# A change to a kernel

A Trainium2 kernel in Tile. Each change is traced through the code before it is run; then its result is given, and at the end why.

## The inputs

From the reference program:

~~~python
kernel_name = 'mk_gnn_preln_d1_gnn_r8_fca230'
_drawn_inputs = setup_inputs
def setup_inputs(seed: int=0):
    np.random.seed(seed)
    _w = jnp.asarray
    def _rec_inputs():
        import jax
        import jax.numpy as jnp
        _gk = jax.random.key(seed)
        x = -0.000202 + 1 * jax.random.normal(jax.random.fold_in(_gk, 1), (6250, 64), jnp.float32)
        _s = jax.random.randint(jax.random.fold_in(_gk, 2), (100000,), 0, 6250, jnp.int32)
        _d = jax.random.randint(jax.random.fold_in(_gk, 3), (100000,), 0, 6250, jnp.int32)
        _loop = jnp.arange(6250, dtype=jnp.int32)
        src = jnp.concatenate([_s, _d, _loop])
        dst = jnp.concatenate([_d, _s, _loop])
        _o = jnp.argsort(dst, stable=True)
        src = src[_o]
        dst = dst[_o]
        edge_attr_64 = -5.16925e-05 + 1.00005 * jax.random.normal(jax.random.fold_in(_gk, 11), (206250, 64), jnp.float32)
        return (x, src, dst, edge_attr_64)
    x, src, dst, edge_attr_64 = _rec_inputs()
    def _L0_gnn_setup():
        import jax, jax.numpy as jnp
        import numpy as np
        N_NODES = 12500
        N_EDGES = 200000
        D = 64
        key = jax.random.key(seed)
        ks = jax.random.split(key, 7)
        x = jax.random.normal(ks[0], (N_NODES, D), dtype=jnp.float32)
        edge_index = jax.random.randint(ks[1], (2, N_EDGES), 0, N_NODES, dtype=jnp.int64)
        edge_attr = jax.random.normal(ks[2], (N_EDGES, D), dtype=jnp.float32)
        s = 1.0 / np.sqrt(D)
        W1 = jax.random.normal(ks[3], (D, D), dtype=jnp.float32) * s
        b1 = jnp.zeros((D,), dtype=jnp.float32)
        W2 = jax.random.normal(ks[4], (D, D), dtype=jnp.float32) * s
        b2 = jnp.zeros((D,), dtype=jnp.float32)
        return {'x': x, 'edge_index': edge_index, 'edge_attr': edge_attr, 'W1': W1, 'b1': b1, 'W2': W2, 'b2': b2}
    _L0_gnn_all = _L0_gnn_setup()
    _L0_gnn_in = {k: v for k, v in _L0_gnn_all.items() if k in ('W1', 'b1', 'W2', 'b2')}
    del _L0_gnn_all
    return {'x': x, 'src': src, 'dst': dst, 'edge_attr_64': edge_attr_64, 'L0_gnn_W1': _L0_gnn_in['W1'], 'L0_gnn_b1': _L0_gnn_in['b1'], 'L0_gnn_W2': _L0_gnn_in['W2'], 'L0_gnn_b2': _L0_gnn_in['b2']}
def setup_inputs(seed=0):
    import zlib
    import numpy as np
    out = dict(_drawn_inputs(seed))
    spreads = {'L0_gnn_b1': (0.0, 0.8), 'L0_gnn_b2': (0.0, 0.8)}
    factors = {}
    for name, (base, spread) in spreads.items():
        noise = np.random.default_rng([zlib.crc32(name.encode()), seed]).standard_normal(out[name].shape)
        drawn = base * np.exp(spread * noise) if base else spread * noise
        out[name] = jnp.asarray(drawn.astype(out[name].dtype))
    for name, factor in factors.items():
        out[name] = (out[name] * factor).astype(out[name].dtype)
    return out
~~~

## The kernel

This version passes the check below.

~~~python
from contextlib import ExitStack
import concourse.bass as bass
import concourse.tile as tile
from concourse import mybir
from concourse.bass import ds
from concourse.masks import make_identity
from concourse._compat import with_exitstack
F32 = mybir.dt.float32
I32 = mybir.dt.int32
I16 = mybir.dt.int16
BF16 = mybir.dt.bfloat16
F16 = mybir.dt.float16
AF = mybir.ActivationFunctionType
ALU = mybir.AluOpType
AX = mybir.AxisListType
DVE = mybir.EngineType.DVE
N, E, D = 6250, 206250, 64
P = 128
G = 8
GE = P * G
NG = E // GE
TE = E - NG * GE
TP, TG = 71, 6
assert TP * TG == TE
TJ = 3
TD = TJ * P - (TE - P)
C = NG * G
CT = TJ + 1
W = 48
WB = 512
R = 4
NB = N // (P * R)
TN = N - NB * P * R
XC = 3
EPS = 1e-5
LOOK = 9
AHEAD = 6
LAG = 2
AB = 4
SB, BB, BN = 10, 5, 125
KB = SB * BB
PART = BB * BN
EVEN, ODD = 4, 2
T = EVEN + ODD
K0, K1 = 2, NG // 2
KS = K1 - K0
ROUND = 1.5 * 2 ** 23
BIAS = 4096
RV = 16
RAW = 4
READY = [min(NG, -(-E * P * R * (c + 1) // (N * GE)) + 1) for c in range(NB)]
@with_exitstack
def kernel_body(
    ctx: ExitStack,
    tc: tile.TileContext,
    x: bass.AP,
    src_main: bass.AP,
    src_tail: bass.AP,
    dst_main: bass.AP,
    dst_tail: bass.AP,
    edge_attr: bass.AP,
    w1: bass.AP,
    b1: bass.AP,
    w2: bass.AP,
    b2: bass.AP,
    out: bass.AP,
):
    nc = tc.nc
    ctx.enter_context(tc.manual_schedule())
    const = ctx.enter_context(tc.tile_pool(name="const", bufs=1))
    edge = ctx.enter_context(tc.tile_pool(name="edge", bufs=LOOK))
    work = ctx.enter_context(tc.tile_pool(name="work", bufs=2))
    dram = ctx.enter_context(tc.tile_pool(name="dram", bufs=1, space=bass.MemoryType.DRAM))
    psum = ctx.enter_context(tc.tile_pool(name="psum", bufs=2, space=bass.MemoryType.PSUM))
    src_sb = const.tile([P, C + CT], I32, name="src_sb")
    dst_sb = const.tile([P, C + CT], I32, name="dst_sb")
    nc.sync.dma_start(out=src_sb[:, :RAW * G], in_=src_main[:, :RAW * G])
    ln_stack = ExitStack()
    lnp = ln_stack.enter_context(tc.tile_pool(name="ln", bufs=2))
    x_sb = lnp.tile([P, NB + 1, R, D], F32, name="x_sb", bufs=1)
    for c in range(0, NB, XC):
        nc.sync.dma_start(
            out=x_sb[:, c:c + XC].rearrange("p b r d -> p b (r d)"),
            in_=x[c * P * R:(c + XC) * P * R, :].rearrange("(b p r) d -> p b (r d)", p=P, r=R),
        )
    nc.sync.dma_start(out=x_sb[:TN, NB, 0, :], in_=x[NB * P * R:, :])
    nc.scalar.dma_start(out=src_sb[:, RAW * G:C], in_=src_main[:, RAW * G:])
    nc.scalar.dma_start(out=dst_sb[:, :C], in_=dst_main)
    eps_sb = const.tile([P, 1], F32, name="eps_sb")
    nc.vector.memset(eps_sb, EPS)
    warm = const.tile([P, 1], F32, name="warm")
    nc.scalar.activation(warm, eps_sb, AF.Sqrt)
    for t_sb, tail in ((src_sb, src_tail), (dst_sb, dst_tail)):
        flat = tail.rearrange("p j -> (p j)")
        nc.scalar.dma_start(out=t_sb[:, C:C + TJ], in_=flat[:TJ * P].rearrange("(p j) -> p j", j=TJ))
        nc.scalar.dma_start(out=t_sb[:, C + TJ:], in_=flat[TE - P:].rearrange("(p j) -> p j", j=1))
    w1_sb = const.tile([D, D], F32, name="w1_sb")
    w2_sb = const.tile([D, D], F32, name="w2_sb")
    b1_sb = const.tile([D, 1], F32, name="b1_sb")
    b2_sb = const.tile([P, D], F32, name="b2_sb")
    nc.scalar.dma_start(out=w1_sb, in_=w1)
    nc.scalar.dma_start(out=w2_sb, in_=w2)
    nc.scalar.dma_start(out=b1_sb, in_=b1.rearrange("(d o) -> d o", o=1))
    nc.scalar.dma_start(out=b2_sb, in_=b2.rearrange("(o d) -> o d", o=1).to_broadcast([P, D]))
    ident = lnp.tile([P, P], F32, name="ident", bufs=1)
    make_identity(nc, ident)
    slots = const.tile([P, WB], F32, name="slots")
    nc.gpsimd.iota(slots, pattern=[[1, WB]], base=1, channel_multiplier=0,
                   allow_small_or_imprecise_dtypes=True)
    ones = const.tile([P, P], F32, name="ones")
    nc.vector.memset(ones, 1.0)
    wslots = psum.tile([P, P], F32, name="wslots", bufs=1)
    nc.vector.tensor_copy(wslots, slots[:, :P])
    ident_b = const.tile([P, P], BF16, name="ident_b")
    nc.vector.tensor_copy(ident_b, ident)
    ones_b = lnp.tile([P, P], BF16, name="ones_b", bufs=1)
    nc.vector.memset(ones_b, 1.0)
    upper = lnp.tile([P, P], BF16, name="upper", bufs=1)
    nc.gpsimd.affine_select(out=upper, in_=ones_b, compare_op=ALU.is_gt, fill=0.0, base=0,
                            pattern=[[1, P]], channel_multiplier=-1)
    ids = const.tile([P, SB], F32, name="ids")
    nc.gpsimd.iota(ids, pattern=[[P, SB]], base=BIAS, channel_multiplier=1,
                   allow_small_or_imprecise_dtypes=True)
    hp = const.tile([P, KB, 3, D], BF16, name="hp")
    nc.vector.memset(hp[:, KB - 1], 0.0)
    h_rows = dram.tile([N, D], F32, name="h_rows")
    z = const.tile([D, N + W], F32, name="z")
    nc.vector.memset(z[:, N:], 0.0)
    def attr_load(ea, g):
        if g < NG:
            nc.sync.dma_start(out=ea.rearrange("p j d -> p (j d)"),
                              in_=edge_attr[g * GE:(g + 1) * GE, :].rearrange("(p j) d -> p (j d)", j=G))
        else:
            nc.sync.dma_start(out=ea[:, :TJ].rearrange("p j d -> p (j d)"),
                              in_=edge_attr[C * P:(C + TJ) * P, :].rearrange("(p j) d -> p (j d)", j=TJ))
            nc.sync.dma_start(out=ea[:, TJ, :], in_=edge_attr[E - P:, :])
    def gather(xg, idx, n, rows):
        for j in range(n):
            nc.gpsimd.indirect_dma_start(
                out=xg[:, j, :], out_offset=None, in_=rows[:, :],
                in_offset=bass.IndirectOffsetOnAxis(ap=idx[:, j:j + 1], axis=0))
    def pool_cols(g):
        if g == NG:
            return CT
        return G - (ODD if g % 2 else EVEN) if K0 <= g // 2 < K1 else G
    def load(g):
        ea = edge.tile([P, G, D], F32, name="ea")
        attr_load(ea, g)
        xg = edge.tile([P, G, D], F32, name="xg")
        gather(xg, src_sb[:, cols_of(g)], pool_cols(g), x if g < RAW else h_rows)
        return ea, xg
    def cols_of(g):
        return slice(g * G, g * G + (G if g < NG else CT))
    loaded = [load(g) for g in range(RAW)]
    def ln_head(c):
        xv, p, n = ((x_sb[:, c:c + XC].rearrange("p b r d -> p (b r) d"), P, XC * R) if c < NB
                    else (x_sb[:TN, NB, 0:1, :], TN, 1))
        s = lnp.tile([P, XC * R], F32, name="ln_s")
        nc.vector.tensor_reduce(s[:p, :n], xv, AX.X, ALU.add)
        nc.vector.tensor_scalar_mul(s[:p, :n], s[:p, :n], 1.0 / D)
        xc = lnp.tile([P, XC * R, D], F32, name="ln_xc")
        nc.vector.tensor_tensor(xc[:p, :n], xv, s[:p, :n].unsqueeze(2).to_broadcast([p, n, D]), ALU.subtract)
        sq = lnp.tile([P, XC * R, D], F32, name="ln_sq")
        nc.scalar.activation(sq[:p, :n], xc[:p, :n], AF.Square)
        return c, xc, sq, p, n
    def ln_rows(c, xc, sq, p, n):
        v = lnp.tile([P, XC * R], F32, name="ln_v")
        nc.vector.tensor_reduce(v[:p, :n], sq[:p, :n], AX.X, ALU.add)
        nc.scalar.activation(v[:p, :n], v[:p, :n], AF.Sqrt, bias=eps_sb[:p], scale=1.0 / D)
        nc.vector.reciprocal(v[:p, :n], v[:p, :n])
        h = lnp.tile([P, XC * R, D], F32, name="ln_h", bufs=3)
        nc.vector.scalar_tensor_tensor(h[:p, :n], xc[:p, :n], 0.0,
                                       v[:p, :n].unsqueeze(2).to_broadcast([p, n, D]),
                                       op0=ALU.max, op1=ALU.mult)
        if c < NB:
            nc.sync.dma_start(
                out=h_rows[c * P * R:(c + XC) * P * R, :].rearrange("(b p r) d -> p b (r d)", p=P, r=R),
                in_=h.rearrange("p (b r) d -> p b (r d)", r=R),
            )
        else:
            nc.sync.dma_start(out=h_rows[NB * P * R:, :], in_=h[:TN, 0, :])
        return c, h
    def ln_turn(c, h):
        for b in range(XC if c < NB else 1):
            pt = psum.tile([D, R, P], F32, name="rows", bufs=2)
            n0 = (c + b) * P * R
            if c < NB:
                for r in range(R):
                    nc.tensor.transpose(pt[:, r, :], h[:, b * R + r, :], ident)
                nc.scalar.copy(z[:, n0:n0 + P * R].rearrange("d (p r) -> d r p", r=R), pt)
            else:
                nc.tensor.transpose(pt[:, 0, :TN], h[:TN, 0, :], ident[:TN, :TN])
                nc.scalar.copy(z[:, n0:N], pt[:, 0, :TN])
    part = const.tile([P, KS, T], BF16, name="part")
    node = const.tile([P, KS, T], F16, name="node")
    nodes_of = const.tile([P, BB], F32, name="nodes_of")
    nc.gpsimd.iota(nodes_of, pattern=[[P, BB]], base=1, channel_multiplier=1, allow_small_or_imprecise_dtypes=True)
    place = const.tile([P, KS, T], F32, name="place")
    spot_rows = dram.tile([KS * T, P], BF16, name="spot_rows")
    of_part = const.tile([P, SB], BF16, name="of_part")
    nc.gpsimd.iota(of_part, pattern=[[1, SB]], base=0, channel_multiplier=0, allow_small_or_imprecise_dtypes=True)
    fits = const.tile([P, KS, T], F32, name="fits")
    def of_sets(t_sb, even):
        v = t_sb[:, K0 * 2 * G:K1 * 2 * G].rearrange("p (k j) -> p k j", j=2 * G)
        return v[:, :, G - EVEN:G] if even else v[:, :, 2 * G - ODD:]
    def whole(out, a, by):
        nc.vector.tensor_scalar(out, a, 1.0 / by, 0.5 / by - 0.5, op0=ALU.mult, op1=ALU.add)
        nc.vector.tensor_scalar(out, out, ROUND, ROUND, op0=ALU.add, op1=ALU.subtract)
    def ranks(pool):
        src_f = pool.tile([P, KS, T], F32, name="src_f")
        nc.vector.tensor_copy(src_f[:, :, :EVEN], of_sets(src_sb, True))
        nc.vector.tensor_copy(src_f[:, :, EVEN:], of_sets(src_sb, False))
        pt = pool.tile([P, KS, T], F32, name="pt")
        whole(pt, src_f, PART)
        nc.vector.scalar_tensor_tensor(src_f, pt, float(-PART), src_f, op0=ALU.mult, op1=ALU.add)
        yield
        mine = pool.tile([P, SB, KS, T], BF16, name="mine")
        for m in range(SB):
            nc.vector.tensor_scalar(mine[:, m], pt, float(m), None, op0=ALU.is_equal)
        yield
        block = pool.tile([P, KS, T], F32, name="block")
        whole(block, src_f, BN)
        nc.vector.scalar_tensor_tensor(src_f, block, float(P - BN), src_f, op0=ALU.mult, op1=ALU.add)
        nc.vector.tensor_scalar(node, src_f, 1.0, None, op0=ALU.add)
        nc.vector.tensor_copy(part, pt)
        yield
        where = pool.tile([P, KS, T], F32, name="where")
        for m in range(SB):
            for k in (0, KS // 2):
                ks = slice(k, k + KS // 2)
                before = psum.tile([P, KS // 2, T], F32, name="pick", bufs=2)
                nc.tensor.matmul(before, upper, mine[:, m, ks], start=True, stop=False)
                for d in range(1, T):
                    nc.tensor.matmul(before[:, :, d:], ones_b, mine[:, m, ks, :T - d], start=False, stop=(d == T - 1))
                if m == 0:
                    nc.vector.tensor_tensor(where[:, ks], before, mine[:, m, ks], ALU.mult)
                else:
                    here = pool.tile([P, KS // 2, T], F32, name="here", bufs=2)
                    nc.vector.scalar_tensor_tensor(here, before, float(m * P), mine[:, m, ks], op0=ALU.add, op1=ALU.mult)
                    nc.vector.tensor_tensor(where[:, ks], where[:, ks], here, ALU.add)
            if m >= 2:
                yield
        nc.vector.scalar_tensor_tensor(place, pt, float(-P), where, op0=ALU.mult, op1=ALU.add)
        nc.vector.tensor_scalar(fits, place, float(P), None, op0=ALU.is_lt)
        nc.vector.scalar_tensor_tensor(place, place, 1.0, fits, op0=ALU.add, op1=ALU.mult)
    def combine(xg, ea, n):
        nc.vector.tensor_tensor(xg[:, :n], xg[:, :n], ea[:, :n], ALU.add)
        msg = work.tile([P, G, D], F32, name="msg", bufs=3)
        nc.scalar.activation(msg[:, :n], xg[:, :n], AF.Relu)
        return msg
    left = const.tile([P, C + CT], I16, name="left")
    flag = const.tile([1, 1], I32, name="flag")
    def find_left():
        nc.vector.tensor_scalar(left, slot, 1.0, None, op0=ALU.is_lt)
        nc.vector.scalar_tensor_tensor(left, slot, float(W), left, op0=ALU.is_gt, op1=ALU.add)
        nc.vector.scalar_tensor_tensor(left, dst_sb, 1.0, left, op0=ALU.add, op1=ALU.mult)
        nc.vector.memset(left[:TD, C + TJ:], 0.0)
        most = const.tile([P, 1], F32, name="most")
        nc.vector.tensor_reduce(most, left, AX.X, ALU.max)
        pf = psum.tile([P, R * D], F32, name="rows", bufs=2)
        nc.tensor.matmul(pf[0:1, 0:1], most, ones[:, 0:1], start=True, stop=True)
        done = const.tile([1, NG + 1], F32, name="done")
        for c in range(-1, NB):
            to = READY[c + 1] + 1 if c + 1 < NB else NG + 1
            fr = READY[c] + 1 if c >= 0 else 0
            if fr < to:
                nc.vector.memset(done[:, fr:to], float(P * R * (c + 1)))
        nc.vector.tensor_tensor(done, base, done, ALU.is_lt)
        late = const.tile([1, 1], F32, name="late")
        nc.vector.tensor_reduce(late, done, AX.X, ALU.max)
        nc.vector.tensor_tensor(flag, late, pf[0:1, 0:1], ALU.add)
    starts = {}
    def window_start(g):
        if g % RV == 0:
            n = min(RV, NG + 1 - g)
            _, vals = nc.values_load_multi_w_load_instructions(
                dst_sb[0:1, g * G:(g + n - 1) * G + 1:G], engines=(DVE,), min_val=0, max_val=N - 1,
                skip_runtime_bounds_check_because="dst holds numbers of nodes")
            for k, v in enumerate(vals):
                starts[g + k] = v
        return starts.pop(g)
    holds, masks, backs, sources, spots, found, picked, halves = {}, {}, {}, {}, {}, {}, {}, {}
    def hold(k):
        oh = hot.tile([P, T, P], F16, name="holds")
        nc.vector.tensor_tensor(oh, place[:, k - K0].unsqueeze(2).to_broadcast([P, T, P]),
                                wslots.unsqueeze(1).to_broadcast([P, T, P]), ALU.is_equal)
        holds[k] = oh
    def mask(k):
        at = hot.tile([P, T, SB], F16, name="at", bufs=1)
        nc.vector.tensor_tensor(at, part[:, k - K0].unsqueeze(2).to_broadcast([P, T, SB]),
                                of_part.unsqueeze(1).to_broadcast([P, T, SB]), ALU.is_equal)
        mk = hot.tile([P, T, SB], F16, name="mask")
        nc.vector.tensor_tensor(mk, at, node[:, k - K0].unsqueeze(2).to_broadcast([P, T, SB]), ALU.mult)
        masks[k] = mk
    def source(k):
        oh, mk = holds.pop(k), masks.pop(k)
        ps = psum.tile([SB, P], F32, name="rows", bufs=2)
        for t in range(T):
            nc.tensor.matmul(ps, mk[:, t, :], oh[:, t, :], start=(t == 0), stop=(t == T - 1))
        col = hot.tile([SB, P], I16, name="source")
        nc.scalar.copy(col, ps)
        line = dram.tile([SB, P], I16, name="source_row", bufs=3)
        nc.sync.dma_start(out=line, in_=col)
        sources[k] = hot.tile([P, SB * P], I16, name="sources")
        nc.sync.dma_start(out=sources[k], in_=line.rearrange("(o m) s -> o (m s)", o=1).to_broadcast([P, SB * P]))
    def spot(k):
        spots[k] = hot.tile([P, T * P], BF16, name="spots")
        nc.sync.dma_start(out=spots[k], in_=spot_rows[(k - K0) * T:(k - K0 + 1) * T, :]
                          .rearrange("(o t) s -> o (t s)", o=1).to_broadcast([P, T * P]))
    def find(k):
        row = sources.pop(k)
        found[k] = hot.tile([P, BB, SB, P], BF16, name="found")
        for b in range(BB):
            nc.vector.tensor_scalar(found[k][:BN, b].rearrange("p m s -> p (m s)"), row[:BN], nodes_of[:BN, b:b + 1], None,
                                    op0=ALU.is_equal)
    def back(k):
        row = spots.pop(k).bitcast(I16)
        backs[k] = hot.tile([P, SB, T, P], BF16, name="backs")
        for m in range(SB):
            nc.vector.tensor_scalar(backs[k][:, m].rearrange("p t s -> p (t s)"), row, ids[:, m:m + 1], None,
                                    op0=ALU.is_equal)
    def slots_of(k, m, n):
        ps = psum.tile([P, 2, 3 * D], F32, name="rows", bufs=2)
        for i in range(n):
            for b in range(BB):
                nc.tensor.matmul(ps[:, i], found[k][:BN, b, m + i, :],
                                 hp[:BN, (m + i) * BB + b].rearrange("p t d -> p (t d)"),
                                 start=(b == 0), stop=(b == BB - 1))
        if m == 0:
            picked[k] = hot.tile([P, SB, 3 * D], BF16, name="picked")
        halves[k, m] = ps[:, :n]
    def slots_out(k, m, n):
        nc.scalar.copy(picked[k][:, m:m + n], halves.pop((k, m)))
    def room(g):
        m = pool_cols(g) if g < NG else G
        _, _, ea, pks = taken[g]
        for i in range(0, G - m, 2):
            n = min(2, G - m - i)
            pk = psum.tile([P, 2, 4, D], F32, name="pick", bufs=2)
            nc.scalar.copy(pk[:, :n, 3], ea[:, m + i:m + i + n])
            pks.append((pk, i, n))
    def pick(g):
        k, t0 = g // 2, EVEN if g % 2 else 0
        for pk, i, n in taken[g][3]:
            for u in range(n):
                for m in range(SB):
                    nc.tensor.matmul(pk[:, u, :3].rearrange("p t d -> p (t d)"), backs[k][:, m, t0 + i + u, :],
                                     picked[k][:, m], start=(m == 0), stop=(m == SB - 1))
    def norm_edges(xg):
        s = work.tile([P, G], F32, name="raw_s")
        nc.vector.tensor_reduce(s, xg, AX.X, ALU.add)
        nc.vector.tensor_scalar_mul(s, s, 1.0 / D)
        nc.vector.tensor_tensor(xg, xg, s.unsqueeze(2).to_broadcast([P, G, D]), ALU.subtract)
        sq = work.tile([P, G, D], F32, name="msg", bufs=3)
        nc.scalar.activation(sq, xg, AF.Square)
        next(steps, None)
        v = work.tile([P, G], F32, name="raw_v")
        nc.vector.tensor_reduce(v, sq, AX.X, ALU.add)
        nc.scalar.activation(v, v, AF.Sqrt, bias=eps_sb, scale=1.0 / D)
        next(steps, None)
        nc.vector.reciprocal(v, v)
        nc.vector.scalar_tensor_tensor(xg, xg, 0.0, v.unsqueeze(2).to_broadcast([P, G, D]),
                                       op0=ALU.max, op1=ALU.mult)
    aggs, hots, taken, msgs, banks = {}, {}, {}, {}, []
    def sum_into_z(g):
        at = window_start(g)
        nc.vector.tensor_tensor(z[:, ds(at, W)], z[:, ds(at, W)], aggs.pop(g), ALU.add)
    def one_hot(g):
        n = G if g < NG else CT
        oh = work.tile([P, G, W], F32, name="oh")
        nc.vector.tensor_tensor(
            oh[:, :n], slot[:, cols_of(g)].unsqueeze(2).to_broadcast([P, n, W]),
            wslots[:, :W].unsqueeze(1).to_broadcast([P, n, W]), ALU.is_equal)
        hots[g] = oh
    def enter(g):
        if g <= NG and g not in taken:
            ea, xg = loaded[g] if g < RAW else load(g)
            taken[g] = [None, xg, ea, []]
    def take(g):
        if g <= NG:
            enter(g)
            n = pool_cols(g)
            full = psum.tile([P, G, D], F32, name="full", bufs=2)
            nc.scalar.copy(full[:, :n], taken[g][2][:, :n])
            taken[g][0] = full
    def messages(g):
        n, m = (G, pool_cols(g)) if g < NG else (CT, CT)
        full, xg, _, pks = taken.pop(g)
        if g < RAW:
            norm_edges(xg)
        nc.vector.tensor_tensor(full[:, :m], full[:, :m], xg[:, :m], ALU.add)
        for pk, i, c in pks:
            nc.vector.tensor_reduce(full[:, m + i:m + i + c], pk[:, :c].rearrange("p j t d -> p j d t"),
                                    AX.X, ALU.add)
        msg = work.tile([P, G, D], F32, name="msg", bufs=3)
        nc.scalar.activation(msg[:, :n], full[:, :n], AF.Relu)
        msgs[g] = msg
    def window_sum(g):
        n, oh, msg = G if g < NG else CT, hots.pop(g), msgs.pop(g)
        if g % AB == 0:
            banks.append(psum.tile([D, AB, W], F32, name="agg", bufs=1))
        pa = banks[-1][:, g % AB]
        for j in range(n):
            nc.tensor.matmul(pa, msg[:, j, :], oh[:, j, :], start=(j == 0), stop=(j == n - 1))
        aggs[g] = pa
    def hidden(c):
        n0 = c * P * R
        p, r = (P, R) if c < NB else (TN, 1)
        p1 = psum.tile([D, P * R], F32, name="rows", bufs=2)
        nc.tensor.matmul(p1[:, :p * r], w1_sb, z[:, n0:n0 + p * r], start=True, stop=True)
        xb = work.tile([P, R, D], F32, name="xb")
        nc.sync.dma_start(out=xb[:p, :r].rearrange("p r d -> p (r d)"),
                          in_=x[n0:n0 + p * r, :].rearrange("(p r) d -> p (r d)", r=r))
        h1 = work.tile([D, R, P], F32, name="h1")
        nc.scalar.activation(h1[:, :r, :p], p1[:, :p * r].rearrange("d (p r) -> d r p", r=r), AF.Relu, bias=b1_sb)
        return h1, xb
    def result(c, h1, xb):
        n0 = c * P * R
        p, r = (P, R) if c < NB else (TN, 1)
        p2 = psum.tile([P, R * D], F32, name="rows", bufs=2)
        for k in range(r):
            nc.tensor.matmul(p2[:p, k * D:(k + 1) * D], h1[:, k, :p], w2_sb, start=True, stop=True)
        o = work.tile([P, R, D], F32, name="o")
        nc.scalar.copy(o[:p, :r].rearrange("p r d -> p (r d)"), p2[:p, :r * D])
        return o, xb
    def store(c, o, xb):
        n0 = c * P * R
        p, r = (P, R) if c < NB else (TN, 1)
        nc.vector.tensor_tensor(xb[:p, :r], xb[:p, :r], b2_sb[:p].unsqueeze(1).to_broadcast([p, r, D]), ALU.add)
        nc.vector.tensor_tensor(o[:p, :r], o[:p, :r], xb[:p, :r], ALU.add)
        nc.sync.dma_start(out=out[n0:n0 + p * r, :].rearrange("(p r) d -> p (r d)", r=r),
                          in_=o[:p, :r].rearrange("p r d -> p (r d)"))
    hid, res = {}, {}
    def blocks_behind(g):
        for c in sorted(res):
            store(c, *res.pop(c))
        for c in sorted(hid):
            res[c] = result(c, *hid.pop(c))
        for c in range(NB):
            if READY[c] == g:
                hid[c] = hidden(c)
    def is_set(k):
        return K0 <= k < K1
    def half(g, groups=True, sets=True):
        k, even = g // 2, g % 2 == 0
        now = sets and is_set(k + 1)
        first = (((0, 2),) if even else ((4, 2), (6, 2))) if now else ()
        if groups:
            enter(g + AHEAD)
        for c in first:
            slots_of(k + 1, *c)
        if even and sets:
            if is_set(k + 2):
                source(k + 2)
            if is_set(k + 3):
                spot(k + 3)
        for c in first:
            slots_out(k + 1, *c)
        if groups:
            if g >= LAG:
                sum_into_z(g - LAG)
                blocks_behind(g - LAG)
            messages(g)
        if now and not even:
            slots_of(k + 1, 8, 2)
        if groups:
            take(g + 1)
        if now and not even:
            slots_out(k + 1, 8, 2)
        ahead = sets and g < NG and is_set((g + 1) // 2)
        if ahead:
            room(g + 1)
        if groups and g >= 1:
            window_sum(g - 1)
        if now and even:
            slots_of(k + 1, 2, 2)
            slots_out(k + 1, 2, 2)
        if ahead:
            pick(g + 1)
        if even:
            if now:
                back(k + 1)
            if sets and is_set(k + 3):
                mask(k + 3)
        elif sets:
            if is_set(k + 2):
                find(k + 2)
            if is_set(k + 3):
                hold(k + 3)
        if groups:
            one_hot(g)
        if g == 8:
            find_left()
    heads, rows = [], []
    with tc.tile_pool(name="rank", bufs=1) as rank:
        steps = ranks(rank)
        for c in range(0, NB + 1, XC):
            heads.append(ln_head(c))
            if len(heads) > 1:
                rows.append(ln_rows(*heads[-2]))
                next(steps)
            if len(rows) > 1:
                ln_turn(*rows[-2])
        rows.append(ln_rows(*heads[-1]))
        ln_turn(*rows[-2])
        ln_turn(*rows[-1])
        base = const.tile([1, NG + 1], F32, name="base")
        nc.vector.tensor_copy(base, dst_sb[0:1, 0:C + 1:G])
        pb = psum.tile([P, R * D], F32, name="rows", bufs=2)
        nc.tensor.matmul(pb[:, :NG + 1], ones[0:1, :], base, start=True, stop=True)
        slot = const.tile([P, C + CT], I16, name="slot")
        nc.vector.scalar_tensor_tensor(
            slot[:, :C].rearrange("p (g j) -> p g j", j=G),
            dst_sb[:, :C].rearrange("p (g j) -> p g j", j=G), 1.0,
            pb[:, :NG].unsqueeze(2).to_broadcast([P, NG, G]), op0=ALU.add, op1=ALU.subtract)
        nc.vector.scalar_tensor_tensor(
            slot[:, C:], dst_sb[:, C:], 1.0,
            pb[:, NG:NG + 1].to_broadcast([P, CT]), op0=ALU.add, op1=ALU.subtract)
        nc.vector.memset(slot[:TD, C + TJ:], 0.0)
        for g in range(AHEAD):
            enter(g)
        take(0)
        for g in range(2 * K0):
            half(g, sets=False)
        for _ in steps:
            pass
    ln_stack.close()
    nc.vector.tensor_tensor(of_sets(slot, True), of_sets(slot, True), fits[:, :, :EVEN], ALU.mult)
    nc.vector.tensor_tensor(of_sets(slot, False), of_sets(slot, False), fits[:, :, EVEN:], ALU.mult)
    with tc.tile_pool(name="nodes", bufs=2) as nodes:
        for k, n in ((0, KB // 2), (KB // 2, KB - 1 - KB // 2), (KB - 1, 1)):
            p = min(BN, N - k * BN)
            h = nodes.tile([P, KB // 2, D], F32, name="h_nodes")
            if p == BN:
                nc.sync.dma_start(out=h[:BN, :n], in_=h_rows[k * BN:(k + n) * BN, :].rearrange("(k p) d -> p k d", p=BN))
            else:
                nc.sync.dma_start(out=h[:p, 0, :], in_=h_rows[k * BN:, :])
            nc.scalar.copy(hp[:p, k:k + n, 0, :], h[:p, :n])
            nc.vector.tensor_tensor(h[:p, :n], h[:p, :n], hp[:p, k:k + n, 0, :], ALU.subtract)
            nc.scalar.copy(hp[:p, k:k + n, 1, :], h[:p, :n])
            nc.vector.tensor_tensor(hp[:p, k:k + n, 2, :], h[:p, :n], hp[:p, k:k + n, 1, :], ALU.subtract)
        spot_f = nodes.tile([P, KS, T], F32, name="spot_f", bufs=1)
        nc.vector.scalar_tensor_tensor(spot_f, part, float(P), place, op0=ALU.mult, op1=ALU.add)
        spot_i = nodes.tile([P, KS * T], I16, name="spot_i", bufs=1)
        nc.vector.scalar_tensor_tensor(spot_i, spot_f.rearrange("p k t -> p (k t)"), float(BIAS - 1),
                                       fits.rearrange("p k t -> p (k t)"), op0=ALU.add, op1=ALU.mult)
        for c in range(0, KS * T, P):
            n = min(P, KS * T - c)
            turned = psum.tile([P, P], BF16, name="rows", bufs=2)
            nc.tensor.transpose(turned[:n], spot_i[:, c:c + n].bitcast(BF16), ident_b)
            sp = nodes.tile([P, P], BF16, name="sp")
            nc.scalar.copy(sp[:n], turned[:n])
            nc.sync.dma_start(out=spot_rows[c:c + n, :], in_=sp[:n])
    hot = ctx.enter_context(tc.tile_pool(name="hot", bufs=2))
    spot(K0)
    hold(K0)
    mask(K0)
    for g in range(2 * K0):
        half(g, groups=False)
    for g in range(2 * K0, NG + 1):
        half(g)
    window_sum(NG)
    for g in range(NG + 1 - LAG, NG + 1):
        sum_into_z(g)
        blocks_behind(g)
    blocks_behind(NG + 1)
    blocks_behind(NG + 2)
    store(NB, *result(NB, *hidden(NB)))
    def all_windows(msg, lf, n):
        for w in range(0, N, WB):
            wn = min(WB, N - w)
            lw = work.tile([P, G], F32, name="lw")
            nc.vector.tensor_scalar(lw[:, :n], lf, float(w), None, op0=ALU.subtract)
            pw = psum.tile([D, WB], F32, name="rows", bufs=2)
            for j in range(n):
                ow = work.tile([P, WB], F32, name="ow")
                nc.vector.tensor_scalar(ow[:, :wn], slots[:, :wn], lw[:, j:j + 1], None, op0=ALU.is_equal)
                nc.tensor.matmul(pw[:, :wn], msg[:, j, :], ow[:, :wn], start=(j == 0), stop=(j == n - 1))
            nc.vector.tensor_tensor(z[:, w:w + wn], z[:, w:w + wn], pw[:, :wn], ALU.add)
    any_left = nc.values_load(flag[0:1, 0:1], min_val=0, max_val=P * N)
    with tc.If(any_left > 0):
        with tc.For_i(0, NG, 1) as i:
            idx = work.tile([P, G], I32, name="idx")
            lf = work.tile([P, G], F32, name="lf")
            nc.vector.tensor_copy(idx, src_sb[:, ds(i * G, G)])
            nc.vector.tensor_copy(lf, left[:, ds(i * G, G)])
            ea = edge.tile([P, G, D], F32, name="ea")
            nc.sync.dma_start(out=ea.rearrange("p j d -> p (j d)"),
                              in_=edge_attr[ds(i * GE, GE), :].rearrange("(p j) d -> p (j d)", j=G))
            xg = edge.tile([P, G, D], F32, name="xg")
            gather(xg, idx, G, h_rows)
            all_windows(combine(xg, ea, G), lf, G)
        ea = edge.tile([P, G, D], F32, name="ea")
        attr_load(ea, NG)
        xg = edge.tile([P, G, D], F32, name="xg")
        gather(xg, src_sb[:, C:], CT, h_rows)
        all_windows(combine(xg, ea, CT), left[:, C:], CT)
        for c in range(NB + 1):
            store(c, *result(c, *hidden(c)))
_OUTS = [((N, D), 'float32')]
def kernel(x, src, dst, edge_attr_64, L0_gnn_W1, L0_gnn_b1, L0_gnn_W2, L0_gnn_b2):
    import numpy as _np
    import concourse.bacc as _bacc
    import concourse.tile as _tile
    from concourse import mybir as _mybir
    from concourse.bass_utils import run_bass_kernel_spmd as _run
    def groups(a):
        a = _np.asarray(a)
        main = a[:NG * GE].reshape(NG, P, G).transpose(1, 0, 2).reshape(P, NG * G)
        return main, a[NG * GE:].reshape(TP, TG)
    src_main, src_tail = groups(src)
    dst_main, dst_tail = groups(dst)
    ins = {
        "x": x, "src_main": src_main, "src_tail": src_tail, "dst_main": dst_main, "dst_tail": dst_tail,
        "edge_attr": edge_attr_64, "w1": L0_gnn_W1, "b1": L0_gnn_b1, "w2": L0_gnn_W2, "b2": L0_gnn_b2,
    }
    nc = _bacc.Bacc("TRN2", target_bir_lowering=False, num_devices=1)
    arrays, args = {}, []
    for name, a in ins.items():
        a = _np.ascontiguousarray(a)
        arrays[f"in_{name}_dram"] = a
        args.append(nc.dram_tensor(f"in_{name}_dram", a.shape, _mybir.dt.from_np(a.dtype), kind="ExternalInput").ap())
    for i, (shape, dtype) in enumerate(_OUTS):
        dt = _mybir.dt.from_np(_np.dtype(dtype))
        args.append(nc.dram_tensor(f"out_{i}_dram", shape, dt, kind="ExternalOutput").ap())
    with _tile.TileContext(nc) as tc:
        kernel_body(tc, *args)
    r = _run(nc, [arrays], core_ids=[0])
    got = tuple(r.results[0][f"out_{i}_dram"] for i in range(len(_OUTS)))
    return got[0]
~~~

## The check

Each version is built for the chip and then run in the instruction-level simulator with its race detector on. The run must end, and the outputs must be finite and agree with the reference within bounds. A version can fail by a data race, a semaphore race, a deadlock, NaN or inf, wrong values, a read of memory that it has not written, or a refusal by the build. The simulator fills memory that was never written with NaN and refuses most reads of bytes that still belong to an earlier tile. Tile gives a tile its slot at its first write; tiles of one tag take their slots in the order in which the code first writes them, while other ready work may be reordered; a deadlock over slots is found when the kernel is built.

## Change 1, to the kernel above

~~~diff
--- before.py
+++ after.py
@@ -31,7 +31,7 @@
 R = 4
 NB = N // (P * R)
 TN = N - NB * P * R
-XC = 3
+XC = 2
 EPS = 1e-5
 LOOK = 9
 AHEAD = 6
@@ -77,13 +77,12 @@
     nc.sync.dma_start(out=src_sb[:, :RAW * G], in_=src_main[:, :RAW * G])
     ln_stack = ExitStack()
     lnp = ln_stack.enter_context(tc.tile_pool(name="ln", bufs=2))
-    x_sb = lnp.tile([P, NB + 1, R, D], F32, name="x_sb", bufs=1)
-    for c in range(0, NB, XC):
+    x_sb = lnp.tile([BN, SB, BB, D], F32, name="x_sb", bufs=1)
+    for m in range(0, SB, XC):
         nc.sync.dma_start(
-            out=x_sb[:, c:c + XC].rearrange("p b r d -> p b (r d)"),
-            in_=x[c * P * R:(c + XC) * P * R, :].rearrange("(b p r) d -> p b (r d)", p=P, r=R),
+            out=x_sb[:, m:m + XC].rearrange("p m b d -> p m (b d)"),
+            in_=x[m * PART:(m + XC) * PART, :].rearrange("(m p b) d -> p m (b d)", p=BN, b=BB),
         )
-    nc.sync.dma_start(out=x_sb[:TN, NB, 0, :], in_=x[NB * P * R:, :])
     nc.scalar.dma_start(out=src_sb[:, RAW * G:C], in_=src_main[:, RAW * G:])
     nc.scalar.dma_start(out=dst_sb[:, :C], in_=dst_main)
     eps_sb = const.tile([P, 1], F32, name="eps_sb")
@@ -121,8 +120,7 @@
     ids = const.tile([P, SB], F32, name="ids")
     nc.gpsimd.iota(ids, pattern=[[P, SB]], base=BIAS, channel_multiplier=1,
                    allow_small_or_imprecise_dtypes=True)
-    hp = const.tile([P, KB, 3, D], BF16, name="hp")
-    nc.vector.memset(hp[:, KB - 1], 0.0)
+    hp = const.tile([BN, KB, 3, D], BF16, name="hp")
     h_rows = dram.tile([N, D], F32, name="h_rows")
     z = const.tile([D, N + W], F32, name="z")
     nc.vector.memset(z[:, N:], 0.0)
@@ -152,54 +150,56 @@
     def cols_of(g):
         return slice(g * G, g * G + (G if g < NG else CT))
     loaded = [load(g) for g in range(RAW)]
-    def ln_head(c):
-        xv, p, n = ((x_sb[:, c:c + XC].rearrange("p b r d -> p (b r) d"), P, XC * R) if c < NB
-                    else (x_sb[:TN, NB, 0:1, :], TN, 1))
-        s = lnp.tile([P, XC * R], F32, name="ln_s")
-        nc.vector.tensor_reduce(s[:p, :n], xv, AX.X, ALU.add)
-        nc.vector.tensor_scalar_mul(s[:p, :n], s[:p, :n], 1.0 / D)
-        xc = lnp.tile([P, XC * R, D], F32, name="ln_xc")
-        nc.vector.tensor_tensor(xc[:p, :n], xv, s[:p, :n].unsqueeze(2).to_broadcast([p, n, D]), ALU.subtract)
-        sq = lnp.tile([P, XC * R, D], F32, name="ln_sq")
-        nc.scalar.activation(sq[:p, :n], xc[:p, :n], AF.Square)
-        return c, xc, sq, p, n
-    def ln_rows(c, xc, sq, p, n):
-        v = lnp.tile([P, XC * R], F32, name="ln_v")
-        nc.vector.tensor_reduce(v[:p, :n], sq[:p, :n], AX.X, ALU.add)
-        nc.scalar.activation(v[:p, :n], v[:p, :n], AF.Sqrt, bias=eps_sb[:p], scale=1.0 / D)
-        nc.vector.reciprocal(v[:p, :n], v[:p, :n])
-        h = lnp.tile([P, XC * R, D], F32, name="ln_h", bufs=3)
-        nc.vector.scalar_tensor_tensor(h[:p, :n], xc[:p, :n], 0.0,
-                                       v[:p, :n].unsqueeze(2).to_broadcast([p, n, D]),
+    def ln_head(m):
+        n = XC * BB
+        xv = x_sb[:, m:m + XC].rearrange("p m b d -> p (m b) d")
+        s = lnp.tile([BN, n], F32, name="ln_s")
+        nc.vector.tensor_reduce(s, xv, AX.X, ALU.add)
+        nc.vector.tensor_scalar_mul(s, s, 1.0 / D)
+        xc = lnp.tile([BN, n, D], F32, name="ln_xc", bufs=3)
+        nc.vector.tensor_tensor(xc, xv, s.unsqueeze(2).to_broadcast([BN, n, D]), ALU.subtract)
+        sq = lnp.tile([BN, n, D], F32, name="ln_sq")
+        nc.scalar.activation(sq, xc, AF.Square)
+        return m, xc, sq
+    def ln_rows(m, xc, sq):
+        n = XC * BB
+        v = lnp.tile([BN, n], F32, name="ln_v")
+        nc.vector.tensor_reduce(v, sq, AX.X, ALU.add)
+        nc.scalar.activation(v, v, AF.Sqrt, bias=eps_sb[:BN], scale=1.0 / D)
+        nc.vector.reciprocal(v, v)
+        h = lnp.tile([BN, n, D], F32, name="ln_h", bufs=SB // XC)
+        nc.vector.scalar_tensor_tensor(h, xc, 0.0, v.unsqueeze(2).to_broadcast([BN, n, D]),
                                        op0=ALU.max, op1=ALU.mult)
-        if c < NB:
-            nc.sync.dma_start(
-                out=h_rows[c * P * R:(c + XC) * P * R, :].rearrange("(b p r) d -> p b (r d)", p=P, r=R),
-                in_=h.rearrange("p (b r) d -> p b (r d)", r=R),
-            )
-        else:
-            nc.sync.dma_start(out=h_rows[NB * P * R:, :], in_=h[:TN, 0, :])
-        return c, h
-    def ln_turn(c, h):
-        for b in range(XC if c < NB else 1):
-            pt = psum.tile([D, R, P], F32, name="rows", bufs=2)
-            n0 = (c + b) * P * R
-            if c < NB:
-                for r in range(R):
-                    nc.tensor.transpose(pt[:, r, :], h[:, b * R + r, :], ident)
-                nc.scalar.copy(z[:, n0:n0 + P * R].rearrange("d (p r) -> d r p", r=R), pt)
-            else:
-                nc.tensor.transpose(pt[:, 0, :TN], h[:TN, 0, :], ident[:TN, :TN])
-                nc.scalar.copy(z[:, n0:N], pt[:, 0, :TN])
+        nc.sync.dma_start(
+            out=h_rows[m * PART:(m + XC) * PART, :].rearrange("(m p b) d -> p m (b d)", p=BN, b=BB),
+            in_=h.rearrange("p (m b) d -> p m (b d)", b=BB),
+        )
+        return m, h
+    def ln_turn(m, h):
+        for i in range(XC):
+            zv = z[:, (m + i) * PART:(m + i + 1) * PART].rearrange("d (p b) -> d b p", b=BB)
+            for b, n in ((0, 3), (3, 2)):
+                pt = psum.tile([D, 3, BN], F32, name="rows", bufs=2)
+                for r in range(n):
+                    nc.tensor.transpose(pt[:, r, :], h[:, i * BB + b + r, :], ident[:BN, :BN])
+                nc.scalar.copy(zv[:, b:b + n], pt[:, :n])
+    def ln_parts(m, h):
+        hv = hp[:, m * BB:(m + XC) * BB]
+        rest = lnp.tile([BN, XC * BB, D], F32, name="ln_xc", bufs=3)
+        nc.scalar.copy(hv[:, :, 0], h)
+        yield
+        nc.vector.tensor_tensor(rest, h, hv[:, :, 0], ALU.subtract)
+        nc.scalar.copy(hv[:, :, 1], rest)
+        yield
+        nc.vector.tensor_tensor(hv[:, :, 2], rest, hv[:, :, 1], ALU.subtract)
     part = const.tile([P, KS, T], BF16, name="part")
     node = const.tile([P, KS, T], F16, name="node")
     nodes_of = const.tile([P, BB], F32, name="nodes_of")
-    nc.gpsimd.iota(nodes_of, pattern=[[P, BB]], base=1, channel_multiplier=1, allow_small_or_imprecise_dtypes=True)
+    nc.gpsimd.iota(nodes_of, pattern=[[1, BB]], base=1, channel_multiplier=BB, allow_small_or_imprecise_dtypes=True)
     place = const.tile([P, KS, T], F32, name="place")
     spot_rows = dram.tile([KS * T, P], BF16, name="spot_rows")
     of_part = const.tile([P, SB], BF16, name="of_part")
     nc.gpsimd.iota(of_part, pattern=[[1, SB]], base=0, channel_multiplier=0, allow_small_or_imprecise_dtypes=True)
-    fits = const.tile([P, KS, T], F32, name="fits")
     def of_sets(t_sb, even):
         v = t_sb[:, K0 * 2 * G:K1 * 2 * G].rearrange("p (k j) -> p k j", j=2 * G)
         return v[:, :, G - EVEN:G] if even else v[:, :, 2 * G - ODD:]
@@ -218,9 +218,6 @@
         for m in range(SB):
             nc.vector.tensor_scalar(mine[:, m], pt, float(m), None, op0=ALU.is_equal)
         yield
-        block = pool.tile([P, KS, T], F32, name="block")
-        whole(block, src_f, BN)
-        nc.vector.scalar_tensor_tensor(src_f, block, float(P - BN), src_f, op0=ALU.mult, op1=ALU.add)
         nc.vector.tensor_scalar(node, src_f, 1.0, None, op0=ALU.add)
         nc.vector.tensor_copy(part, pt)
         yield
@@ -241,8 +238,23 @@
             if m >= 2:
                 yield
         nc.vector.scalar_tensor_tensor(place, pt, float(-P), where, op0=ALU.mult, op1=ALU.add)
+        fits = pool.tile([P, KS, T], F32, name="fits")
         nc.vector.tensor_scalar(fits, place, float(P), None, op0=ALU.is_lt)
         nc.vector.scalar_tensor_tensor(place, place, 1.0, fits, op0=ALU.add, op1=ALU.mult)
+        spot_f = pool.tile([P, KS, T], F32, name="src_f")
+        nc.vector.scalar_tensor_tensor(spot_f, pt, float(P), place, op0=ALU.mult, op1=ALU.add)
+        spot_i = pool.tile([P, KS * T], I16, name="spot_i")
+        nc.vector.scalar_tensor_tensor(spot_i, spot_f.rearrange("p k t -> p (k t)"), float(BIAS - 1),
+                                       fits.rearrange("p k t -> p (k t)"), op0=ALU.add, op1=ALU.mult)
+        for c in range(0, KS * T, P):
+            n = min(P, KS * T - c)
+            turned = psum.tile([P, P], BF16, name="rows", bufs=2)
+            nc.tensor.transpose(turned[:n], spot_i[:, c:c + n].bitcast(BF16), ident_b)
+            sp = work.tile([P, P], BF16, name="sp")
+            nc.scalar.copy(sp[:n], turned[:n])
+            nc.sync.dma_start(out=spot_rows[c:c + n, :], in_=sp[:n])
+        nc.vector.tensor_tensor(of_sets(slot, True), of_sets(slot, True), fits[:, :, :EVEN], ALU.mult)
+        nc.vector.tensor_tensor(of_sets(slot, False), of_sets(slot, False), fits[:, :, EVEN:], ALU.mult)
     def combine(xg, ea, n):
         nc.vector.tensor_tensor(xg[:, :n], xg[:, :n], ea[:, :n], ALU.add)
         msg = work.tile([P, G, D], F32, name="msg", bufs=3)
@@ -324,7 +336,7 @@
         for i in range(n):
             for b in range(BB):
                 nc.tensor.matmul(ps[:, i], found[k][:BN, b, m + i, :],
-                                 hp[:BN, (m + i) * BB + b].rearrange("p t d -> p (t d)"),
+                                 hp[:, (m + i) * BB + b].rearrange("p t d -> p (t d)"),
                                  start=(b == 0), stop=(b == BB - 1))
         if m == 0:
             picked[k] = hot.tile([P, SB, 3 * D], BF16, name="picked")
@@ -346,6 +358,12 @@
                 for m in range(SB):
                     nc.tensor.matmul(pk[:, u, :3].rearrange("p t d -> p (t d)"), backs[k][:, m, t0 + i + u, :],
                                      picked[k][:, m], start=(m == 0), stop=(m == SB - 1))
+    def fill():
+        next(steps, None)
+        while split:
+            if next(split[0], True) is None:
+                break
+            split.pop(0)
     def norm_edges(xg):
         s = work.tile([P, G], F32, name="raw_s")
         nc.vector.tensor_reduce(s, xg, AX.X, ALU.add)
@@ -353,11 +371,11 @@
         nc.vector.tensor_tensor(xg, xg, s.unsqueeze(2).to_broadcast([P, G, D]), ALU.subtract)
         sq = work.tile([P, G, D], F32, name="msg", bufs=3)
         nc.scalar.activation(sq, xg, AF.Square)
-        next(steps, None)
+        fill()
         v = work.tile([P, G], F32, name="raw_v")
         nc.vector.tensor_reduce(v, sq, AX.X, ALU.add)
         nc.scalar.activation(v, v, AF.Sqrt, bias=eps_sb, scale=1.0 / D)
-        next(steps, None)
+        fill()
         nc.vector.reciprocal(v, v)
         nc.vector.scalar_tensor_tensor(xg, xg, 0.0, v.unsqueeze(2).to_broadcast([P, G, D]),
                                        op0=ALU.max, op1=ALU.mult)
@@ -403,14 +421,20 @@
         for j in range(n):
             nc.tensor.matmul(pa, msg[:, j, :], oh[:, j, :], start=(j == 0), stop=(j == n - 1))
         aggs[g] = pa
+    xbs = {}
+    def old_rows(c):
+        n0 = c * P * R
+        p, r = (P, R) if c < NB else (TN, 1)
+        xb = work.tile([P, R, D], F32, name="xb")
+        nc.sync.dma_start(out=xb[:p, :r].rearrange("p r d -> p (r d)"),
+                          in_=x[n0:n0 + p * r, :].rearrange("(p r) d -> p (r d)", r=r))
+        return xb
     def hidden(c):
         n0 = c * P * R
         p, r = (P, R) if c < NB else (TN, 1)
         p1 = psum.tile([D, P * R], F32, name="rows", bufs=2)
         nc.tensor.matmul(p1[:, :p * r], w1_sb, z[:, n0:n0 + p * r], start=True, stop=True)
-        xb = work.tile([P, R, D], F32, name="xb")
-        nc.sync.dma_start(out=xb[:p, :r].rearrange("p r d -> p (r d)"),
-                          in_=x[n0:n0 + p * r, :].rearrange("(p r) d -> p (r d)", r=r))
+        xb = xbs.pop(c) if c in xbs else old_rows(c)
         h1 = work.tile([D, R, P], F32, name="h1")
         nc.scalar.activation(h1[:, :r, :p], p1[:, :p * r].rearrange("d (p r) -> d r p", r=r), AF.Relu, bias=b1_sb)
         return h1, xb
@@ -494,8 +518,8 @@
     heads, rows = [], []
     with tc.tile_pool(name="rank", bufs=1) as rank:
         steps = ranks(rank)
-        for c in range(0, NB + 1, XC):
-            heads.append(ln_head(c))
+        for m in range(0, SB, XC):
+            heads.append(ln_head(m))
             if len(heads) > 1:
                 rows.append(ln_rows(*heads[-2]))
                 next(steps)
@@ -504,6 +528,7 @@
         rows.append(ln_rows(*heads[-1]))
         ln_turn(*rows[-2])
         ln_turn(*rows[-1])
+        split = [ln_parts(*r) for r in rows]
         base = const.tile([1, NG + 1], F32, name="base")
         nc.vector.tensor_copy(base, dst_sb[0:1, 0:C + 1:G])
         pb = psum.tile([P, R * D], F32, name="rows", bufs=2)
@@ -525,32 +550,6 @@
         for _ in steps:
             pass
     ln_stack.close()
-    nc.vector.tensor_tensor(of_sets(slot, True), of_sets(slot, True), fits[:, :, :EVEN], ALU.mult)
-    nc.vector.tensor_tensor(of_sets(slot, False), of_sets(slot, False), fits[:, :, EVEN:], ALU.mult)
-    with tc.tile_pool(name="nodes", bufs=2) as nodes:
-        for k, n in ((0, KB // 2), (KB // 2, KB - 1 - KB // 2), (KB - 1, 1)):
-            p = min(BN, N - k * BN)
-            h = nodes.tile([P, KB // 2, D], F32, name="h_nodes")
-            if p == BN:
-                nc.sync.dma_start(out=h[:BN, :n], in_=h_rows[k * BN:(k + n) * BN, :].rearrange("(k p) d -> p k d", p=BN))
-            else:
-                nc.sync.dma_start(out=h[:p, 0, :], in_=h_rows[k * BN:, :])
-            nc.scalar.copy(hp[:p, k:k + n, 0, :], h[:p, :n])
-            nc.vector.tensor_tensor(h[:p, :n], h[:p, :n], hp[:p, k:k + n, 0, :], ALU.subtract)
-            nc.scalar.copy(hp[:p, k:k + n, 1, :], h[:p, :n])
-            nc.vector.tensor_tensor(hp[:p, k:k + n, 2, :], h[:p, :n], hp[:p, k:k + n, 1, :], ALU.subtract)
-        spot_f = nodes.tile([P, KS, T], F32, name="spot_f", bufs=1)
-        nc.vector.scalar_tensor_tensor(spot_f, part, float(P), place, op0=ALU.mult, op1=ALU.add)
-        spot_i = nodes.tile([P, KS * T], I16, name="spot_i", bufs=1)
-        nc.vector.scalar_tensor_tensor(spot_i, spot_f.rearrange("p k t -> p (k t)"), float(BIAS - 1),
-                                       fits.rearrange("p k t -> p (k t)"), op0=ALU.add, op1=ALU.mult)
-        for c in range(0, KS * T, P):
-            n = min(P, KS * T - c)
-            turned = psum.tile([P, P], BF16, name="rows", bufs=2)
-            nc.tensor.transpose(turned[:n], spot_i[:, c:c + n].bitcast(BF16), ident_b)
-            sp = nodes.tile([P, P], BF16, name="sp")
-            nc.scalar.copy(sp[:n], turned[:n])
-            nc.sync.dma_start(out=spot_rows[c:c + n, :], in_=sp[:n])
     hot = ctx.enter_context(tc.tile_pool(name="hot", bufs=2))
     spot(K0)
     hold(K0)
@@ -559,12 +558,14 @@
         half(g, groups=False)
     for g in range(2 * K0, NG + 1):
         half(g)
+    xbs[NB] = old_rows(NB)
+    for c in sorted(hid):
+        res[c] = result(c, *hid.pop(c))
     window_sum(NG)
+    for c in sorted(res):
+        store(c, *res.pop(c))
     for g in range(NG + 1 - LAG, NG + 1):
         sum_into_z(g)
-        blocks_behind(g)
-    blocks_behind(NG + 1)
-    blocks_behind(NG + 2)
     store(NB, *result(NB, *hidden(NB)))
     def all_windows(msg, lf, n):
         for w in range(0, N, WB):
~~~

### Trace

1. The hunks in order.
 - `XC` goes from 3 to 2, now counting parts.
 - `x_sb` becomes `[BN, SB, BB, D]`, loaded in five DMAs.
 - `hp` becomes `[BN, KB, 3, D]`; the memset of its last column goes.
 - `ln_head`, `ln_rows`, `ln_turn` work on parts; tag `ln_xc` gets 3 slots and `ln_h` 5; a generator `ln_parts` writes `hp`.
 - `nodes_of` gets a new iota; `fits` leaves `const`.
 - `ranks` loses `block` and gains `fits`, `spot_f` (tag `src_f`), `spot_i`, the transposes into `rows`, `sp` in `work`, the `spot_rows` stores and the two products on `slot`.
 - `slots_of` reads `hp[:, ...]`.
 - `fill()` replaces two `next(steps, None)` calls.
 - `old_rows` and `xbs` are split out of `hidden`.
 - The LN loop runs over parts, and `split` is made after it.
 - The `nodes` block is removed.
 - The end of the main loop is unrolled by hand.

2. Constants: N = 6250, NG = 201, SB = 10, BB = 5, BN = 125, PART = 625, KB = 50, K0 = 2, KS = 98, T = 6. Ten parts of 625 cover 6250 exactly, so no tail remains. `(m p b)` puts node 625m + 5p + b at partition p, column 5m + b. Loads at m = 0, 2, 4, 6, 8 fill every column, and the `h_rows` store inverts the same mapping.

3. Does `ln_turn` write the right columns of `z`? `zv` is `d (p b) -> d b p`, shape [64, 5, 125]; transposes of `h[:, i * BB + b + r, :]` fill up to three rows of `pt`, 3 x 125 x 4 = 1500 bytes, inside a 2 KiB bank. The pairs `(0, 3), (3, 2)` cover b = 0..4. For m = 8, i = 1 the range is 5625..6250. The [125, 64] input meets `ident[:BN, :BN]`. This closes.

4. Does the lookup agree? `node` is `src_f + 1`, with `src_f` = src - 625*pt in 0..624, so values run 1..625, exact in F16. `nodes_of[p, b]` is 1 + b + 5p, matching `hp[p, 5m + b]`. Only `[:BN]` is used, and slot value 0 matches nothing. It closes by the iota `pattern=[[1, BB]], base=1, channel_multiplier=BB`.

5. Is `slot` bound when the end of `ranks` runs? Yields: three, then eight for m = 2..9, eleven in all. The LN loop calls `next(steps)` four times. `norm_edges` runs for g = 0..3, two fills each, giving eight more. The twelfth `next`, in `messages(3)`, runs the final part. `slot` is written before `half(0)`. The products touch groups 4 and up, whose `one_hot` comes later, and `find_left` comes at g = 8. `spot_f` reuses the one `src_f` slot after the last reader, `node`. This closes.

6. Who writes `hp` now? The memset and the `nodes` block are gone, so only `ln_parts` does. `split = [ln_parts(*r) for r in rows]` has five generators, for m = 0, 2, 4, 6, 8. Each has two `yield`s, thus three stages: a writes `hv[:, :, 0]`, b writes `hv[:, :, 1]`, c writes `hv[:, :, 2]`. Are all fifteen stages driven?

7. `fill` by hand. `next(split[0], True)` returns None at a yield and the loop breaks; at exhaustion it returns True, the generator is popped and the next one starts.
 - Fill 1: 0a. Fill 2: 0b.
 - Fill 3: 0c, then 1a. Fill 4: 1b.
 - Fill 5: 1c, 2a. Fill 6: 2b.
 - Fill 7: 2c, 3a. Fill 8: 3b.
 Fills 9, 10 and 11 would be needed for 3c with 4a, 4b and 4c.

8. Is there a ninth fill, or a drain? `fill()` is called only in `norm_edges`, and `messages` calls that only under `if g < RAW`, with RAW = 4; g runs once over each value. That is eight. After the first halves stand `for _ in steps:` / `pass`, which drains `steps` only, and then `ln_stack.close()`. Nothing printed drains `split`. So `hp[:, 30:40, 2]` (parts 6 and 7, third term) and all of `hp[:, 40:50]` (parts 8 and 9) are never written.

9. Are those bytes read? In `half(3, groups=False)`, k = 1, `is_set(2)` holds, so `first` is `((4, 2), (6, 2))`. `slots_of(2, 6, 2)` reads `hp[:, (m + i) * BB + b].rearrange("p t d -> p (t d)")`, all 192 columns, the third 64 of column 30 unwritten. `slots_of(2, 8, 2)` follows and reads columns 40..49, wholly unwritten. No condition on the data guards this. `hp` lies in `const`, opened before `ln` and `rank`, so no earlier tile's values stand there: the bytes hold the simulator's NaN fill. A zero in `found` does not mask a NaN in a product, so `picked` would carry it onward.

10. Does the build stop earlier for space? `ln`: `x_sb` 13312 to 12800, `ln_xc` 6144 to 7680, `ln_sq` 6144 to 5120, `ln_h` 9216 to 12800, net +3584. `rank`: `fits` replaces `block`, plus `spot_i` 1176. `const` loses `fits`, 2352. `work` gains `sp`, 2 x 256 = 512. Net at the LN peak is about +2.9 KB on roughly 195 KB, against about 208 KiB usable per the Trainium skill's page on SBUF. The other peak has `hot` open: `found` 25600, `backs` 30720, `picked` 7680, `sources` 5120, `spots` and `holds` 3072 each, plus small tiles. With `const`, `edge` and `work` it stands near the limit, but there the change nets 512 - 2352 = -1840 bytes, below a total that was built. PSUM tags are unchanged: `full` 2, `pick` 2, `rows` 2, `agg` 1, `wslots` 1, eight banks.

11. Slots of `ln_xc`: two heads are live at once in three slots. Each `rest` is first written in stage b and read last in stage c, one generator after another; the last, 3b's, ends at its scalar copy. `ln_h` has a slot per pair of parts. No cycle appears.

12. The tail: READY[11] = 198 + 1 = 199, and `blocks_behind(199)` runs at g = 201, leaving `hid` = {11}; READY[10] = 183, so `res` is empty. The new loops do `result(11)` and `store(11)`; no block is READY at 200 or 201, so the dropped calls lose nothing. `xb` holds blocks 11 and 12 in two slots. `hidden(NB)` pops `xbs[NB]` after the last sums. This closes.

13. Weighing: layout, lookup, space and tail all close. The one fault is certain on every schedule: eight fills drive only stages up to 3b, and `slots_of(2, 6, 2)` then reads unwritten bytes of `hp`. The forecast is a read of never-written memory, with NaN as its consequence if the run were judged by values instead.

Verdict before the run: it reads memory that it has not written, or goes out of bounds (chance of passing: 3 in 100).

### Result

The version read memory that it had not written, or went out of bounds.

~~~text
RuntimeError: Attempt to read data for sbuf tensor hp_120 (id: 22) accessed memory that's partially uninitialized
~~~

## Why change 1 failed

Another version passed the same check. Against the failing version:

~~~diff
--- before.py
+++ after.py
@@ -359,7 +359,10 @@
                     nc.tensor.matmul(pk[:, u, :3].rearrange("p t d -> p (t d)"), backs[k][:, m, t0 + i + u, :],
                                      picked[k][:, m], start=(m == 0), stop=(m == SB - 1))
     def fill():
+        split_step()
         next(steps, None)
+        split_step()
+    def split_step():
         while split:
             if next(split[0], True) is None:
                 break
@@ -465,12 +468,11 @@
                 hid[c] = hidden(c)
     def is_set(k):
         return K0 <= k < K1
-    def half(g, groups=True, sets=True):
+    def half(g, sets=True):
         k, even = g // 2, g % 2 == 0
         now = sets and is_set(k + 1)
         first = (((0, 2),) if even else ((4, 2), (6, 2))) if now else ()
-        if groups:
-            enter(g + AHEAD)
+        enter(g + AHEAD)
         for c in first:
             slots_of(k + 1, *c)
         if even and sets:
@@ -480,21 +482,19 @@
                 spot(k + 3)
         for c in first:
             slots_out(k + 1, *c)
-        if groups:
-            if g >= LAG:
-                sum_into_z(g - LAG)
-                blocks_behind(g - LAG)
-            messages(g)
+        if g >= LAG:
+            sum_into_z(g - LAG)
+            blocks_behind(g - LAG)
+        messages(g)
         if now and not even:
             slots_of(k + 1, 8, 2)
-        if groups:
-            take(g + 1)
+        take(g + 1)
         if now and not even:
             slots_out(k + 1, 8, 2)
         ahead = sets and g < NG and is_set((g + 1) // 2)
         if ahead:
             room(g + 1)
-        if groups and g >= 1:
+        if g >= 1:
             window_sum(g - 1)
         if now and even:
             slots_of(k + 1, 2, 2)
@@ -511,8 +511,7 @@
                 find(k + 2)
             if is_set(k + 3):
                 hold(k + 3)
-        if groups:
-            one_hot(g)
+        one_hot(g)
         if g == 8:
             find_left()
     heads, rows = [], []
@@ -547,15 +546,28 @@
         take(0)
         for g in range(2 * K0):
             half(g, sets=False)
+        while split:
+            split_step()
         for _ in steps:
             pass
     ln_stack.close()
     hot = ctx.enter_context(tc.tile_pool(name="hot", bufs=2))
-    spot(K0)
-    hold(K0)
-    mask(K0)
-    for g in range(2 * K0):
-        half(g, groups=False)
+    for k in (K0, K0 + 1):
+        hold(k)
+        mask(k)
+        source(k)
+        spot(k)
+    back(K0)
+    find(K0)
+    for m in range(0, SB, 2):
+        slots_of(K0, m, 2)
+        slots_out(K0, m, 2)
+    room(2 * K0)
+    pick(2 * K0)
+    spot(K0 + 2)
+    hold(K0 + 2)
+    mask(K0 + 2)
+    find(K0 + 1)
     for g in range(2 * K0, NG + 1):
         half(g)
     xbs[NB] = old_rows(NB)
~~~

After the change `hp` is written only by the five `ln_parts` generators, three stages each, held in `split`. Only `fill()` advances them, and only `norm_edges` calls it: twice for each of groups 0 to 3, eight calls. A call ends at the first yield it meets, so the eight run 0a, 0b, 0c+1a, 1b, 1c+2a, 2b, 2c+3a, 3b. The printed `for _ in steps:` drains `steps`, not `split`. Stage 3c and all of the fifth generator never run: the third term of columns 30..39 and all of columns 40..49 stay unwritten.

The first such read is likely `slots_of(2, 6, 2)` in `half(3, groups=False)`: column 30 has two of three terms written, which fits "partially uninitialized" on `hp`.

The repair calls `split_step()` twice per `fill()`. Eleven calls are needed and sixteen come; `while split:` would drain anything still left. The other lines of that diff rearrange the prologue, whose `slots_of` calls still read all of `hp`. Every byte is then written before `slots_of`, a cure. The kernel before the change filled `hp` in its `nodes` block.

The rule, unwritten bytes may as a rule not be read, is the check's. The code shows a chip would be harmed (not run): sources in parts 8 and 9 would take leftover bytes as features.

The trace in hindsight. Steps 7 and 8 decided it: eight fills end at 3b, and nothing drains `split`. Step 9 named the tile and the reading call, and its column 30, written in two terms of three, agrees with the message's "partially uninitialized". The recount gives 4 + 8 = 12 advances of `steps`, 11 needed for `split`, +2920 bytes at the LN peak for the tiles that step 10 lists, and READY[11] = 199. Step 10's "roughly 195 KB" is an estimate; the run got past the build, which settles the space and slot doubts of steps 10 and 11. The tail of step 12 was not reached in the failing run; the passing diff leaves those lines as they are.

To carry over. When a bulk write is turned into a generator advanced from inside other work, count the advances its caller really makes against the stages of all generators, and look for a drain before the first read of the buffer.
